# A change to a kernel

A Trainium2 kernel in raw Bass. Each change is traced through the code before it is run; then its result is given, and at the end why.

## The inputs

From the reference program:

~~~python
kernel_name = 'mk_adj_seq_d2_adj_r2_354db5'
~~~

The reference program's inputs, by name, type and shape:

~~~text
x: float32 [16, 512, 128]
adj: int32 [16, 512, 512]
L0_gnn_W1: float32 [128, 128]
L0_gnn_a1: float32 [256, 1]
L0_gnn_W2: float32 [128, 128]
L0_gnn_a2: float32 [256, 1]
L0_gnn_w_ff1: float32 [128, 512]
L0_gnn_b_ff1: float32 [512]
L0_gnn_w_ff2: float32 [512, 128]
L0_gnn_b_ff2: float32 [128]
L0_gnn_g_ln1: float32 [128]
L0_gnn_b_ln1: float32 [128]
L0_gnn_g_ln2: float32 [128]
L0_gnn_b_ln2: float32 [128]
L1_gnn_Wq: float32 [128, 128]
L1_gnn_bq: float32 [128]
L1_gnn_Wk: float32 [128, 128]
L1_gnn_bk: float32 [128]
L1_gnn_Wv: float32 [4, 128, 128]
L1_gnn_bv: float32 [4, 128]
L1_gnn_Wo: float32 [128, 128]
L1_gnn_bo: float32 [128]
L1_gnn_W1: float32 [128, 512]
L1_gnn_b1: float32 [512]
L1_gnn_W2: float32 [512, 128]
L1_gnn_b2: float32 [128]
L1_gnn_g1: float32 [128]
L1_gnn_beta1: float32 [128]
L1_gnn_g2: float32 [128]
L1_gnn_beta2: float32 [128]
~~~

## The kernel

This version passes the check below. Parts that the changes do not touch are left out, as marked.

~~~python
from contextlib import ExitStack
import concourse.bass as bass
from concourse import mybir
F32 = mybir.dt.float32
BF16 = mybir.dt.bfloat16
I32 = mybir.dt.int32
I8 = mybir.dt.int8
ALU = mybir.AluOpType
ACT = mybir.ActivationFunctionType
AX = mybir.AxisListType
P = 128
HEADS = 8
LN_EPS = 1e-5
# ... lines 14 to 19 left out
    def __init__(self, x, ff, rel):
        self.B, self.N, self.D = x.shape
        self.C = self.N // P
        self.F = ff
        self.FC = ff // P
        self.R = rel
        self.DH = self.D // HEADS
        assert self.D == P and self.N == 512 and self.F == 512 and self.DH == 16
def settle(eng, w):
    eng.sem_inc(w["settled"], 1)
COLUMNS = ["L0_gnn_g_ln1", "L0_gnn_b_ln1", "L0_gnn_b_ff2", "L0_gnn_g_ln2", "L0_gnn_b_ln2", "L1_gnn_bo",
           "L1_gnn_g1", "L1_gnn_beta1", "L1_gnn_b2"]
class Preparation:
    def __init__(self, nc, z, w, io, keep, sb, banks, lent):
        def sem(name):
            return keep.enter_context(nc.semaphore("prep_" + name))
        D, R = z.D, z.R
        self.nc, self.z, self.w, self.banks = nc, z, w, banks
# ... lines 38 to 42 left out
        self.rows = sb("rows", [3, NB])
# ... lines 44 to 46 left out
        self.turned, self.copied, self.mult, self.wcat_ready = sem("turned"), sem("copied"), sem("mult"), sem("wcat_ready")
# ... lines 48 to 50 left out
        raw1, raw2, a1_in, a2_in, rows = self.raw1, self.raw2, self.a1_in, self.a2_in, self.rows
# ... lines 52 to 74 left out
        for dst, src in self.late_loads:
            sp.dma_start(dst, src).then_inc(self.late_loaded, 16)
    def gpsimd(self, pool):
        ident, ident_b = self.w["ident"], self.w["ident_b"]
# ... lines 79 to 87 left out
        D, banks = self.z.D, self.banks
        for dst, src in self.loads:
# ... lines 90 to 109 left out
        D, banks, ident = self.z.D, self.banks, self.w["ident"]
# ... lines 111 to 122 left out
        D, R, w = self.z.D, self.z.R, self.w
        rows, rest, part, part2, acc = self.rows, self.rest, self.part, self.part2, self.acc
        count = [0]
        def then(ins):
            count[0] += 1
            ins.then_inc(self.chain, 1)
            dve.wait_ge(self.chain, count[0])
# ... lines 130 to 141 left out
        then(dve.scalar_tensor_tensor(out=acc[:, :], in0=part[:, :], scalar=e[0:3, 1:2], in1=acc[:, :],
                                      op0=ALU.mult, op1=ALU.add))
        then(dve.scalar_tensor_tensor(out=acc[:, :], in0=part2[:, :], scalar=e[0:3, 2:3], in1=acc[:, :],
                                      op0=ALU.mult, op1=ALU.add))
# ... lines 146 to 150 left out
        self.z, self.w, self.xs, self.codes, self.scratch, self.sem = z, w, xs, codes, scratch, sem
        H, N, C, D, R6 = HEADS, z.N, z.C, z.D, 6 * z.DH
        at = [0]
        def take(words, parts=P):
            at[0] += words
            return shared[0:parts, at[0] - words:at[0]]
        self.q_stack0 = take(H * N // 2, R6 + 2).bitcast(BF16).rearrange("p (h n) -> p h n", h=H)
        self.k_stack0 = take(H * N // 2, R6 + 2).bitcast(BF16).rearrange("p (h n) -> p h n", h=H)
        self.x_own, self.y_t = take(N), take(N)
# ... lines 160 to 192 left out
        DH = self.z.DH
# ... lines 194 to 198 left out
        sp.dma_start(self.x_own[:, :], self.xs[:, 0, :, :].rearrange("p c d -> p (c d)")).then_inc(self.sem("x_own"), 16)
# ... lines 200 to 211 left out
        D, w = self.z.D, self.w
# ... lines 213 to 220 left out
        D, DH = self.z.D, self.z.DH
# ... lines 222 to 232 left out
        R6, g, s, hh = 6 * self.z.DH, n // 16, n // 4, n % 4
# ... lines 234 to 237 left out
            pe.wait_ge(self.sem("peak_read"), n - len(banks) + 1)
# ... lines 239 to 241 left out
        g, s, hh = n // 16, n // 4, n % 4
        dve.wait_ge(self.sem("peak_ready"), n + 1)
        dve.tensor_reduce(self.top[g][:, hh, s % 4:s % 4 + 1], banks[n % len(banks)], AX.X, ALU.max,
                          negate=True).then_inc(self.sem("peak_read"), 1)
    def turn_top(self, pe, bank):
        pe.wait_ge(self.sem("peak_read"), 16)
        pe.transpose(bank[0:16, 0:P], self.top[0][:, :, :].rearrange("p h c -> p (h c)"),
                     self.w["ident"][:, :]).then_inc(self.sem("top0_done"), 1)
# ... lines 250 to 262 left out
    rows = stack[6 * 16:6 * 16 + 2, :, :].rearrange("r h n -> r (h n)")
    return eng.dma_start(rows.rearrange("r (a q) -> r a q", q=P), w["ones"][0:2, :].unsqueeze(1).to_broadcast([2, HEADS * 4, P]))
BLOCKS = 6
# ... lines 266 to 268 left out
    count, _, _, N = blocks.shape
# ... lines 270 to 272 left out
def graph_layer(nc, z, w, io, xs, codes, other, general, flagged, shared, first_qk, sem_b, keep):
    with ExitStack() as ctx:
        def sb(name, shape, dt=F32):
            return ctx.enter_context(nc.sbuf_tensor("a_" + name, shape, dt))
        def ps(name, shape, dt=F32):
            return ctx.enter_context(nc.psum_tensor("a_" + name, shape, dt))
        def sem(name):
            return keep.enter_context(nc.semaphore("a_" + name))
        B, N, D, C, FC = z.B, z.N, z.D, z.C, z.FC
# ... lines 282 to 284 left out
        x_t = sb("x_t", [P, N])
# ... lines 286 to 296 left out
        inv = [sb(f"inv{k}", [P, C]) for k in range(2)]
        y = [sb(f"y{k}", [P, C, D]) for k in range(2)]
        stats = [sb(f"stats{k}", [P, C, 6]) for k in range(2)]
        mv = [sb(f"mv{k}", [P, C, 2]) for k in range(2)]
        lnv = [sb(f"lnv{k}", [P, C]) for k in range(2)]
        rstd = [sb(f"rstd{k}", [P, C]) for k in range(2)]
        shift = sb("shift", [P, C])
        h_t = sb("h_t", [P, N])
        y1_t = sb("y1_t", [P, N])
        hid = sb("hid", [P, FC, N])
        pair = ps("pair", [P, 2, 512])
        turn = ps("turn", [P, 512])
        row = [ps(f"row{k}", [P, 512]) for k in range(2)]
        out = ps("out", [P, 512])
        mid = [ps(f"mid{k}", [P, 512]) for k in range(2)]
# ... lines 312 to 320 left out
        x_turned, x_t_ready = sem("x_turned"), sem("x_t_ready")
# ... lines 322 to 332 left out
        summed = [sem(f"summed{k}") for k in range(2)]
        stats_ready = [sem(f"stats_ready{k}") for k in range(2)]
        mv_ready = [sem(f"mv_ready{k}") for k in range(2)]
        ln_done = [sem(f"ln_done{k}") for k in range(2)]
        rstd_ready = [sem(f"rstd_ready{k}") for k in range(2)]
        shift_ready = sem("shift_ready")
        centred = [sem(f"centred{k}") for k in range(2)]
# ... lines 340 to 342 left out
        mid_done, hid_ready = sem("mid_done"), sem("hid_ready")
# ... lines 344 to 347 left out
        ctx.enter_context(nc.allow_non_contiguous_dma(reason="a few hundred values, once"))
        block = ctx.enter_context(nc.Block())
        def steps(eng, step):
            for t in range(4):
                if t == 2:
                    eng.wait_ge(prep.late_loaded, 16 * len(prep.late_loads))
                step(t, True, t >= 1, t >= 2, t >= 3, True)
            with eng.Fori(4, B - 1) as t:
                step(t, True, True, True, True, True)
            step(B - 1, True, True, True, True, False)
# ... lines 358 to 366 left out
        def _(sp):
            def load(t):
                sp.wait_ge(x_turned, t)
                settle(sp, w)
                sp.dma_start(x_in[:, :, :], io["x"][t, :, :].rearrange("(p c) d -> p c d", c=C)).then_inc(x_loaded, 16)
                sp.wait_ge(code_ready, C * t)
                settle(sp, w)
                sp.dma_start(adj_in[:, :, :], io["adj"][t, :, :].rearrange("(p c) j -> p c j", c=C)).then_inc(adj_loaded, 16)
                sp.dma_start(xs[:, t, :, :], io["x"][t, :, :].rearrange("(p c) d -> p c d", c=C)).then_inc(xs_loaded, 16)
            load(0)
            load(1)
            prep.sync(sp)
            with sp.Fori(2, B) as t:
                load(t)
            sp.wait_ge(x_kept, 1)
            sp.wait_ge(scaled[0], B - 1)
            first_qk.move(sp)
# ... lines 384 to 386 left out
            def turn_x(b):
                pe.wait_ge(x_loaded, 16 * b + 16)
                if not (isinstance(b, int) and b < 3):
                    pe.wait_ge(summed[0], b - 2)
                for c in range(C):
                    mm = pe.transpose(turn[:, c * P:(c + 1) * P], x_in[:, c, :], ident[:, :])
                mm.then_inc(x_turned, 1)
# ... lines 394 to 537 left out
                pe.wait_ge(sem_b("x_own"), 16)
# ... lines 539 to 670 left out
            def keep_x(b):
                act.wait_ge(n_turned, b + 1)
                act.wait_ge(summed[0], b + 1)
                act.activation(xs[:, b, :, :].rearrange("p c d -> p (c d)"), mid[1][:, :], ACT.Identity,
                               bias=w["col"]["L0_gnn_b_ln2"], scale=w["col"]["L0_gnn_g_ln2"]).then_inc(x_kept, 1)
# ... lines 676 to 679 left out
            def centre(b):
                act.wait_ge(shift_ready, b + 1)
                act.wait_ge(n_turned, b)
                for c in range(C):
                    act.activation(y[1][:, c, :], mid[0][:, c * P:(c + 1) * P], ACT.Identity, bias=shift[:, c:c + 1],
                                   scale=rstd[1][:, c:c + 1]).then_inc(centred[1], 1)
            def hidden(b, f):
                act.wait_ge(mid_done, FC * b + f + 1)
                act.wait_ge(ff_done, b)
                act.activation(hid[:, f, :], mid[f % 2][:, :], ACT.Relu, bias=w["bff1"][0][:, f:f + 1]).then_inc(hid_ready, 1)
# ... lines 690 to 865 left out
                dve.scalar_tensor_tensor(out=y1_t[:, :], in0=out[:, :], scalar=w["col"]["L0_gnn_b_ff2"], in1=h_t[:, :],
                                         op0=ALU.add, op1=ALU.add).then_inc(summed[1], 1)
# ... lines 868 to 877 left out
        def _(pool):
            def step(t, begin, first, second, feed, more):
                if begin and isinstance(t, int) and t == 0:
                    encode(pool, 0, range(C))
                if second:
                    scale_hw(t - 2)
                if more:
                    if first:
                        pool.wait_ge(scaled[0], t)
                    encode(pool, t + 1, range(C))
                if isinstance(t, int) and t == 3:
                    first_qk.pads(pool)
            def scale_hw(b):
                pool.wait_ge(inv_ready[1], b + 1)
                pool.wait_ge(round2_done, b)
                settle(pool, w)
                pool.tensor_tensor(hw_n[:, :, :], hw[:, :, 0:D], inv[1][:, :].unsqueeze(2).to_broadcast([P, C, D]),
                                   ALU.mult).then_inc(scaled[1], 1)
            prep.gpsimd(pool)
            steps(pool, step)
            for b in range(2):
# ... lines 899 to 905 stand in the diff
        def ps(name, shape, dt=F32):
            return ctx.enter_context(nc.psum_tensor("b_" + name, shape, dt))
        B, N, D, C, H, DH, R = z.B, z.N, z.D, z.C, HEADS, z.DH, z.R
        G, GH = 2, HEADS // 2
        S = G * C
        T = 3 * DH
# ... lines 912 to 917 stand in the diff
        parts, rest = first_qk.parts, first_qk.rest
        val = [first_qk.val0, sb("val1", [P, C, H, 32])]
# ... lines 920 to 926 left out
        o_t = [sb(f"o_t{k}", [P, N]) for k in range(G)]
        inv = [sb(f"inv{k}", [P, C, GH]) for k in range(G)]
        o = first_qk.o
        y = sb("y", [P, C, D])
        o_all_t = y[:, :, :].rearrange("p c d -> p (c d)")
        stats = sb("stats", [P, C, 6])
        mv = sb("mv", [P, C, 2])
        lnv = sb("lnv", [P, C])
        rstd = sb("rstd", [P, C])
        shift = sb("shift", [P, C])
        score = [ps(f"score{k}", [P, 2, N]) for k in range(2)]
# ... lines 938 to 943 stand in the diff
                (3, "late", "turn_o", -1), (4, "early", "v0", 1), (4, "late", "out", -1), (5, "late", "y", -1),
                (6, "early", "v1", 1), (6, "late", "top0", 1), (7, "late", "o0", 0)],
# ... lines 946 to 953 left out
        def reads_before(path, b, name):
            pos = [at[2] for at in ITEMS[path]].index(name)
            def count(turn, end):
                return sum(0 <= t + by < end for t in range(turn + 1)
                           for n, (_, _, _, by) in enumerate(ITEMS[path]) if t < turn or n < pos)
            if isinstance(b, int):
# ... lines 960 to 978 stand in the diff
            eng.wait_ge(flagged, 1)
            flag = eng.value_load(general[0:1, 0:1], min_val=0, max_val=1)
            with eng.If(flag):
# ... lines 982 to 985 left out
        def _(sp):
            def run(path, rels):
# ... lines 988 to 996 left out
                    sp.dma_start(x_own[:, :], xs[:, b, :, :].rearrange("p c d -> p (c d)")).then_inc(sem("x_own"), 16)
# ... lines 998 to 1003 left out
                def turn(b, par):
# ... lines 1005 to 1010 left out
                turns(sp, turn)
                for n in range(2):
# ... lines 1013 to 1018 stand in the diff
            def run(path, rels):
                NR = len(rels)
                def peaks(b, par, s, hh):
# ... lines 1022 to 1028 left out
                    past(pe, sem("peak_read"), (S * b + s) * GH + hh - 1)
# ... lines 1030 to 1045 left out
                def weigh(t, par, s, rel):
# ... lines 1047 to 1050 left out
                    if rel is None:
                        pe.wait_ge(sem("exp_ready"), 2 * (S * b + s) + 2)
                        if isinstance(b, int) and b < 2 and s == 0:
                            pe.wait_ge(sem("pads0"), 2)
                            pe.wait_ge(consts, b if path == 0 else 1)
                        if s == 0 and not (path == 0 and isinstance(b, int) and b == 0):
                            pe.wait_ge(sem("misc_read"), reads_before(path, *((b - 1, "v1") if path == 0 else (b, "v3"))) + 1)
                        if c == 0:
                            past(pe, sem("o_t_ready"), G * b + g)
# ... lines 1060 to 1067 stand in the diff
                                       start=(c == 0 and rel is None), stop=(c == C - 1 and rel == NR - 1))
                    mm.then_inc(sem("weighed" if rel is None else "picked_used"), 1)
                def item(t, name, by):
# ... lines 1071 to 1073 left out
                    past(pe, sem("misc_read"), reads_before(path, t, name))
# ... lines 1075 to 1078 left out
                        pe.wait_ge(sem("x_own"), 16 * (b + 1))
# ... lines 1080 to 1088 left out
                        pe.wait_ge(sem("peak_read"), (S * b + (g + 1) * C) * GH)
# ... lines 1090 to 1092 left out
                        pe.wait_ge(sem("o_t_ready"), G * b + g + 1)
# ... lines 1094 to 1104 left out
                def turn(b, par):
                    for s in range(S):
# ... lines 1107 to 1119 left out
                        peaks(b, par, s, 3)
                        for name, by in items(path, s, "late"):
                            item(b, name, by)
# ... lines 1123 to 1130 stand in the diff
                NR = len(rels)
                def exps(b, s, u):
# ... lines 1133 to 1140 stand in the diff
                                   scale=float(DH) ** -0.5).then_inc(sem("exp_ready"), 1)
                def keep_o(b, par, s):
                    b, par, s = moved(b, par, s, -2)
                    if not live(b) or s % C != C - 1:
                        return
                    g = s // C
                    act.wait_ge(sem("picked_used"), NR * (S * b + s + 1))
                    act.wait_ge(sem(f"o{g}_done"), b)
                    act.copy(o_t[g][:, :], o_ps[:, :]).then_inc(sem("o_t_ready"), 1)
# ... lines 1150 to 1167 left out
                        last.then_inc(sem("misc_read"), 1)
# ... lines 1169 to 1175 left out
                        act.mul(dval[R - 1][:, c, :, 0:DH], src[:, 0, :, :], -1.0).then_inc(sem("misc_read"), 1)
                    elif name == "turn_o":
                        act.wait_ge(sem("centred"), C * b)
                        act.copy(o_all_t[:, :], misc[:, :]).then_inc(sem("misc_read"), 1)
                    elif name == "y":
                        act.copy(y[:, :, :], misc[:, :].rearrange("p (c d) -> p c d", c=C)).then_inc(sem("misc_read"), 1)
# ... lines 1182 to 1186 left out
                    act.wait_ge(sem("misc_read"), reads_before(path, t, name) + 1)
# ... lines 1188 to 1198 left out
                        act.wait_ge(sem("misc_read"), reads_before(path, t, "qk"[n]) + 1)
# ... lines 1200 to 1202 left out
                        act.wait_ge(sem("mv_ready"), C * b + C)
                        act.activation(lnv[:, :], mv[:, :, 1], ACT.Ln, bias=w["eps"][:, :]).then_inc(sem("ln_done"), 1)
                        act.wait_ge(sem("ln_done"), b + 1)
                        act.wait_ge(sem("centred"), C * b)
                        act.activation(rstd[:, :], lnv[:, :], ACT.Exp, scale=-0.5).then_inc(sem("rstd_ready"), 1)
                def centre(b, chunks):
                    if live(b):
                        act.wait_ge(sem("shift_ready"), b + 1)
                        for c in chunks:
                            act.activation(xs[:, b, c, :], y[:, c, :], ACT.Identity, bias=shift[:, c:c + 1],
                                           scale=rstd[:, c:c + 1]).then_inc(sem("centred"), 1)
                def turn(b, par):
                    for s in range(S):
# ... lines 1216 to 1229 left out
                        if s not in (3, 5):
                            for name, by in items(path, s, "late"):
                                item(b, par, name, by)
                                load_tops(b, par, name, by)
# ... lines 1234 to 1242 stand in the diff
                NR = len(rels)
                def peaks(b, par, s, hh):
                    b, par, s = moved(b, par, s, LEAD)
# ... lines 1246 to 1248 left out
                    dve.wait_ge(sem("peak_ready"), (S * b + s) * GH + hh + 1)
                    if c == 0 and hh == 0:
                        dve.wait_ge(sem(f"top{g}_done"), b)
                    dve.tensor_reduce(top[g][:, hh, c:c + 1], peak[hh % 2][:, :], AX.X, ALU.max,
                                      negate=True).then_inc(sem("peak_read"), 1)
                def pick(b, par, s):
                    b, par, s = moved(b, par, s, -1)
                    if not live(b):
                        return
                    dve.wait_ge(sem("exp_ready"), 2 * (S * b + s) + 2)
                    for rel in range(NR):
# ... lines 1260 to 1273 stand in the diff
                        else:
                            dve.tensor_scalar(mask[rel][:, :, :], codes[:, b, :, :], 0.0, None, ALU.is_lt)\
                               .then_inc(sem("mask_low"), 1)
                            dve.wait_ge(sem("mask_low"), b + 1)
                            dve.scalar_tensor_tensor(out=mask[rel][:, :, :].rearrange("p c n -> p (c n)"),
                                                     in0=codes[:, b, :, :].rearrange("p c n -> p (c n)"), scalar=float(R - 1),
                                                     in1=mask[rel][:, :, :].rearrange("p c n -> p (c n)"),
                                                     op0=ALU.is_gt, op1=ALU.add).then_inc(sem("mask_ready"), 1)
# ... lines 1282 to 1293 left out
                                          ALU.subtract).then_inc(sem("misc_read"), 1)
# ... lines 1295 to 1301 left out
                           .then_inc(sem("misc_read"), 1)
# ... lines 1303 to 1307 left out
                        dve.wait_ge(sem("turn_o_done"), b)
# ... lines 1309 to 1333 left out
                def turn(b, par):
                    for s in range(S):
# ... lines 1336 to 1352 left out
                                masks(b, par)
                        if s == 5:
# ... lines 1355 to 1362 stand in the diff
            pool.memset(val[1][:, :, :, DH:DH + 1], 1.0)
            for k in range(1, R):
                last = pool.memset(dval[k][:, :, :, DH:32], 0.0)
            last.then_inc(consts, 1)
            def run(path, rels):
                NR = len(rels)
                def pick(b, par, s):
                    if not live(b):
                        return
                    past(pool, sem("mask_ready"), 2 * b if path == 0 else b + 1)
                    for rel in range(NR):
# ... lines 1374 to 1380 stand in the diff
                def third_part(b, n):
                    if live(b):
                        pool.wait_ge(sem(f"part1_ready{n}"), b + 1)
                        pool.tensor_tensor(parts[n][:, 2, :], rest[n][:, :], parts[n][:, 1, :],
                                           ALU.subtract).then_inc(sem(f"part2_ready{n}"), 1)
                def turn(b, par):
                    for s in range(S):
                        pick(b, par, s)
                        if s in (1, 4):
# ... lines 1390 to 1547 stand in the diff
                            "g1", "beta1", "g2", "beta2")]
def build(nc, io, out):
    z = Sizes(io["x"], io["L0_gnn_w_ff1"].shape[1], io["L1_gnn_Wv"].shape[0])
    with ExitStack() as keep:
        def sb(name, shape, dt=F32, till=keep):
            return till.enter_context(nc.sbuf_tensor(name, shape, dt))
        xs = sb("xs", [P, z.B, z.C, z.D])
        codes = sb("codes", [P, z.B, z.C, z.N], I8)
        other = sb("other", [P, 1])
        general = sb("general", [1, 1], I32)
        flagged = keep.enter_context(nc.semaphore("flagged"))
        w = {
            "settled": keep.enter_context(nc.semaphore("settled")),
# ... lines 1561 to 1571 left out
        shared = sb("shared", [P, z.B * z.C * (z.D + 4)])
        scratch = nc.dram_tensor("scratch", [2, 2, BLOCKS, z.DH, HEADS, z.N], BF16, kind="Internal").ap()
        made = {}
        def sem(name):
            if name not in made:
                made[name] = keep.enter_context(nc.semaphore("b_" + name))
            return made[name]
        first_qk = FirstQueries(z, w, xs, codes, scratch, shared, sem, sb)
        w["wff1"], w["wff2"] = [None, sb("wff1_1", [P, z.F])], [None, sb("wff2_1", [P, z.FC, z.D])]
        with ExitStack() as first:
            w["wcat"] = sb("wcat", [P, z.D + 4], till=first)
# ... lines 1583 to 1590 stand in the diff
    from concourse.bass_utils import run_bass_kernel_spmd
    nc = bacc.Bacc("TRN2", target_bir_lowering=False, num_devices=1)
    arrays, io = {}, {}
    for name in INPUTS:
        a = np.ascontiguousarray(inputs[name])
        arrays["in_" + name] = a
        io[name] = nc.dram_tensor("in_" + name, a.shape, mybir.dt.from_np(a.dtype), kind="ExternalInput").ap()
# ... lines 1598 to 1601 left out
~~~

## The check

Each version is built for the chip and then run in the instruction-level simulator with its race detector on. The run must end, and the outputs must be finite and agree with the reference within bounds. A version can fail by a data race, a semaphore race, a deadlock, NaN or inf, wrong values, a read of memory that it has not written, or a refusal by the build. The simulator fills memory that was never written with NaN and refuses most reads of bytes that still belong to an earlier tile. The race detector takes semaphore waits and drains, with what follows from them, as order. Queue order serves between TensorE's matmuls and transposes, except in the row-tile case below; on another engine it does not order a compute instruction's write after an earlier compute instruction's read, whatever the distance. It also counts as data races, when nothing orders them, two engines on one PSUM bank and 32-partition quadrant, reads included; two matmuls from different row tiles of one tiling mode into one bank and quadrant; and two Pool instructions in which different Q7 cores both read or both write the same 16 partitions, the cores being counted from each operand's start partition. A wait on an engine's compute instruction covers its earlier compute instructions. Most reads of SBUF or PSUM bytes last written under another tensor's name are refused, padding included.

## Change 1, to the kernel above

~~~diff
--- before.py
+++ after.py
@@ -899,7 +899,7 @@
                 scale_hw(B - 2 + b)
                 for n in range(2):
                     first_qk.third_part(pool, b, n)
-def attention(nc, block, z, w, xs, codes, general, flagged, scratch, first_qk, sem, keep):
+def attention(nc, block, z, w, xs, codes, general, flagged, scratch, first_qk, sem, shared, out, keep):
     with ExitStack() as ctx:
         def sb(name, shape, dt=F32):
             return ctx.enter_context(nc.sbuf_tensor("b_" + name, shape, dt))
@@ -912,6 +912,7 @@
         K = 6 * DH
         LEAD = 6
         POOL_HEADS = 3
+        FREE = 1
         q_stack = [first_qk.q_stack0, sb("q_stack1", [K + 2, H, N], BF16)]
         k_stack = [first_qk.k_stack0, sb("k_stack1", [K + 2, H, N], BF16)]
         x_own, y_t = first_qk.x_own, first_qk.y_t
@@ -938,6 +939,9 @@
         peak = [ps(f"peak{k}", [P, N]) for k in range(2)]
         o_ps = ps("o_ps", [P, N])
         misc = ps("misc", [P, 512])
+        ff = FeedForward(z, w, xs, out, shared,
+                         (score[0][:, 0, :], [score[0][:, 1, :], score[1][:, 0, :], score[1][:, 1, :], peak[0][:, :]],
+                          peak[1][:, :], o_ps[:, :]), sem("centred"), sb, lambda name: keep.enter_context(nc.semaphore("c_" + name)))
         consts = keep.enter_context(nc.semaphore("b_consts"))
         ITEMS = {
             0: [(0, "late", "q", 2), (1, "late", "o1", -1), (2, "late", "top1", 0), (3, "early", "k", 2),
@@ -960,19 +964,26 @@
                 return count(b, B)
             first, each = count(2, 99), count(3, 99) - count(2, 99)
             return b * each + (first - 2 * each)
-        def turns(eng, turn):
+        def turns(eng, turn, last=lambda: None):
             for b in range(2):
                 turn(b, b)
             with eng.Fori(1, B // 2 - 1) as half:
                 for k in range(2):
                     turn(2 * half + k, k)
-            for b in range(B - 2, B + 1):
+            for b in range(B - 2, B):
                 turn(b, b % 2)
+            last()
         def past(eng, sem, value):
             if not isinstance(value, int) or value > 0:
                 eng.wait_ge(sem, value)
         def moved(b, par, s, by):
             return b + (s + by) // S, (par + (s + by) // S) % 2, (s + by) % S
+        def pool_heads(b, s):
+            return POOL_HEADS - (isinstance(b, int) and b == B - 1 and s >= FREE)
+        def pool_picks(steps):
+            return POOL_HEADS * steps - (max(0, steps - S * (B - 1) - FREE) if isinstance(steps, int) else 0)
+        def vector_picks(steps):
+            return (GH - POOL_HEADS) * steps + (max(0, steps - S * (B - 1) - FREE) if isinstance(steps, int) else 0)
         def at_most(value, bound):
             return min(value, bound) if isinstance(value, int) else value
         def both_paths(eng, run):
@@ -1013,6 +1024,7 @@
                     sp.wait_ge(sem(f"parts_out{n}"), 48 * B)
             load_ones(sp, w, k_stack[1]).then_inc(sem("ones_in1"), 16)
             both_paths(sp, run)
+            ff.store_all(sp)
         @block.tensor
         def _(pe):
             ident, ident_b = w["ident"], w["ident_b"]
@@ -1060,8 +1072,9 @@
                         src, v = prob[s % 2], val[par]
                     else:
                         n = NR * (S * b + s) + rel
-                        pe.wait_ge(sem("picked_pool"), POOL_HEADS * (n + 1))
-                        pe.wait_ge(sem("picked_dve"), (GH - POOL_HEADS) * (n + 1))
+                        by_pool = pool_heads(b, s)
+                        pe.wait_ge(sem("picked_pool"), NR * pool_picks(S * b + s) + by_pool * (rel + 1))
+                        pe.wait_ge(sem("picked_dve"), NR * vector_picks(S * b + s) + (GH - by_pool) * (rel + 1))
                         src, v = picked[(NR * s + rel) % 2], dval[par if path == 0 else rel]
                     for hh in range(GH):
                         mm = pe.matmul(o_ps[32 * hh:32 * hh + 32, :], v[:, c, GH * g + hh, :], src[:, hh, :],
@@ -1123,8 +1136,44 @@
                 def weigh_picked(b, par, s):
                     for rel in range(NR):
                         weigh(b, par, s, rel)
-                turns(pe, turn)
+                def last():
+                    weigh_picked(B, 0, 0)
+                    weigh(B, 0, 0, None)
+                    pe.wait_ge(sem("peak_read"), S * B * GH)
+                    ff.turn_x(pe, 0)
+                    ff.up(pe, 0, 0)
+                    weigh_picked(B, 0, 1)
+                    pe.wait_ge(sem("misc_read"), reads_before(path, B, "o1"))
+                turns(pe, turn, last)
             both_paths(pe, run)
+            ff.turn_x(pe, 1)
+            ff.second(pe, 0)
+            pe.wait_ge(sem("o_t_ready"), G * B)
+            for c in range(C):
+                mm = pe.transpose(misc[:, c * P:(c + 1) * P], o_t[1][:, c * P:(c + 1) * P], ident[:, :])
+            mm.then_inc(sem("o1_done"), 1)
+            ff.up(pe, 1, 1)
+            pe.wait_ge(sem("last_read"), 1)
+            for c in range(C):
+                mm = pe.transpose(misc[:, c * P:(c + 1) * P], o[:, c, :], ident[:, :])
+            mm.then_inc(sem("turn_o_done"), 1)
+            ff.turn_back(pe, 0)
+            ff.turn_x(pe, 2)
+            ff.second(pe, 1)
+            pe.wait_ge(sem("last_read"), 2)
+            pe.matmul(misc[:, :], w["wo"][:, :], o_all_t[:, :], start=True, stop=True).then_inc(sem("out_done"), 1)
+            ff.up(pe, 2, 0)
+            pe.wait_ge(sem("last_read"), 3)
+            for c in range(C):
+                mm = pe.transpose(misc[:, c * P:(c + 1) * P], y_t[:, c * P:(c + 1) * P], ident[:, :])
+            mm.then_inc(sem("y_done"), 1)
+            ff.turn_back(pe, 1)
+            ff.tensor_step(pe, 3, 1)
+            with pe.Fori(2, B // 2) as half:
+                for k in range(2):
+                    ff.tensor_step(pe, 2 * half + k, k)
+            ff.second(pe, B - 1)
+            ff.turn_back(pe, B - 1)
         @block.scalar
         def _(act):
             def run(path, rels):
@@ -1133,8 +1182,8 @@
                     if not live(b):
                         return
                     if u == 0:
-                        past(act, sem("picked_pool"), POOL_HEADS * NR * (S * b + s - 1))
-                        past(act, sem("picked_dve"), (GH - POOL_HEADS) * NR * (S * b + s - 1))
+                        past(act, sem("picked_pool"), NR * pool_picks(S * b + s - 1))
+                        past(act, sem("picked_dve"), NR * vector_picks(S * b + s - 1))
                         past(act, sem("weighed"), S * b + s - 1)
                     act.wait_ge(sem(f"score_ready{u}"), S * b + s + 1)
                     act.activation(prob[s % 2][:, 2 * u:2 * u + 2, :], score[u][:, :, :], ACT.Exp,
@@ -1234,9 +1283,36 @@
                         if s == 0:
                             centre(b - 2, (2, 3))
                         if s == 7:
-                            centre(b - 1, range(C) if isinstance(b, int) and b == B else (0, 1))
-                turns(act, turn)
+                            centre(b - 1, (0, 1))
+                def last():
+                    keep_o(B, 0, 0)
+                    centre(B - 2, (2, 3))
+                    ff.keep_x(act, 0, 0)
+                    ff.hidden(act, 0)
+                    keep_o(B, 0, 1)
+                turns(act, turn, last)
             both_paths(act, run)
+            for n in range(2):
+                act.wait_ge(sem(f"parts_out{n}"), 48 * B)
+            ff.keep_x(act, 1, 1)
+            ff.hidden(act, 1)
+            act.wait_ge(sem("centred"), C * (B - 1))
+            act.wait_ge(sem("turn_o_done"), B)
+            act.copy(o_all_t[:, :], misc[:, :]).then_inc(sem("last_read"), 1)
+            ff.keep_x(act, 2, 0)
+            ff.hidden(act, 2)
+            act.wait_ge(sem("y_done"), B)
+            act.copy(y[:, :, :], misc[:, :].rearrange("p (c d) -> p c d", c=C)).then_inc(sem("last_read"), 1)
+            ff.keep_x(act, 3, 1)
+            ff.hidden(act, 3)
+            act.wait_ge(sem("shift_ready"), B)
+            for c in range(C):
+                act.activation(xs[:, B - 1, c, :], y[:, c, :], ACT.Identity, bias=shift[:, c:c + 1],
+                               scale=rstd[:, c:c + 1]).then_inc(sem("centred"), 1)
+            with act.Fori(2, B // 2) as half:
+                for k in range(2):
+                    ff.keep_x(act, 2 * half + k, k)
+                    ff.hidden(act, 2 * half + k)
         @block.vector
         def _(dve):
             def run(path, rels):
@@ -1260,14 +1336,14 @@
                         n = NR * (S * b + s) + rel
                         past(dve, sem("picked_used"), n - 1)
                         m = mask[par if path == 0 else rel][:, s % C, :]
-                        for hh in range(POOL_HEADS, GH):
+                        for hh in range(pool_heads(b, s), GH):
                             dve.tensor_tensor(picked[(NR * s + rel) % 2][:, hh, :], prob[s % 2][:, hh, :], m,
                                               ALU.mult).then_inc(sem("picked_dve"), 1)
                 def masks(b, par):
                     if not live(b):
                         return
-                    past(dve, sem("picked_pool"), POOL_HEADS * NR * S * b)
-                    past(dve, sem("picked_dve"), (GH - POOL_HEADS) * NR * S * b)
+                    past(dve, sem("picked_pool"), NR * pool_picks(S * b))
+                    past(dve, sem("picked_dve"), NR * vector_picks(S * b))
                     for rel, code in enumerate(rels):
                         if code is not None:
                             dve.tensor_scalar(mask[rel][:, :, :], codes[:, b, :, :], code, None, ALU.is_equal)
@@ -1355,8 +1431,58 @@
                             norm_stats(b)
                         if s == 6:
                             shifts(b - 1)
-                turns(dve, turn)
+                def last():
+                    ff.take(dve, 0)
+                    pick(B, 0, 0)
+                turns(dve, turn, last)
             both_paths(dve, run)
+            ff.take(dve, 1)
+            ff.take(dve, 2)
+            ff.add(dve, 0, 0)
+            src = misc[:, :].rearrange("p (c h k) -> p c h k", c=C, h=GH)
+            dve.wait_ge(sem("turn_o_done"), B - 1)
+            dve.wait_ge(sem("o1_done"), B)
+            dve.reciprocal(inv[1][:, :, :], src[:, :, :, DH]).then_inc(sem("inv_ready1"), 1)
+            dve.wait_ge(sem("inv_ready1"), B)
+            dve.tensor_tensor(o[:, :, GH * DH:].rearrange("p c (h d) -> p c h d", h=GH), src[:, :, :, 0:DH],
+                              inv[1][:, :, :].unsqueeze(3).to_broadcast([P, C, GH, DH]), ALU.mult).then_inc(sem("last_read"), 1)
+            ff.norm(dve, 0)
+            ff.take(dve, 3)
+            ff.add(dve, 1, 1)
+            dve.wait_ge(sem("y_done"), B - 1)
+            dve.wait_ge(sem("out_done"), B)
+            dve.scalar_tensor_tensor(out=y_t[:, :], in0=misc[:, :], scalar=w["col"]["L1_gnn_bo"],
+                                     in1=xs[:, B - 1, :, :].rearrange("p c d -> p (c d)"),
+                                     op0=ALU.add, op1=ALU.add).then_inc(sem("last_read"), 1)
+            ff.norm(dve, 1)
+            ff.take(dve, 4)
+            ff.add(dve, 2, 0)
+            dve.wait_ge(sem("shift_ready"), B - 1)
+            dve.wait_ge(sem("last_read"), 4)
+            for c in range(C):
+                dve.bn_stats(stats[:, c, :], y[:, c, :]).then_inc(sem("stats_ready"), 1)
+            dve.wait_ge(sem("stats_ready"), C * B)
+            for c in range(C):
+                dve.bn_aggr(mv[:, c, :], stats[:, c, :]).then_inc(sem("mv_ready"), 1)
+            dve.wait_ge(sem("mv_ready"), C * B)
+            dve.wait_ge(sem("centred"), C * (B - 1))
+            ff.inverse_root(dve, ff.last_root, 0, mv, rstd)
+            dve.scalar_tensor_tensor(out=shift[:, :], in0=mv[:, :, 0], scalar=-1.0, in1=rstd[:, :],
+                                     op0=ALU.mult, op1=ALU.mult).then_inc(sem("shift_ready"), 1)
+            ff.norm(dve, 2)
+            ff.take(dve, 5)
+            ff.add(dve, 3, 1)
+            ff.norm(dve, 3)
+            with dve.Fori(2, B // 2 - 1) as half:
+                for k in range(2):
+                    t = 2 * half + k + 1
+                    ff.take(dve, t + 1)
+                    ff.add(dve, t - 1, k)
+                    ff.norm(dve, t - 1)
+            ff.take(dve, B - 1)
+            for b in range(B - 2, B):
+                ff.add(dve, b, b % 2)
+                ff.norm(dve, b)
         @block.gpsimd
         def _(pool):
             pool.memset(val[1][:, :, :, DH + 1:32], 0.0)
@@ -1374,7 +1500,7 @@
                         n = NR * (S * b + s) + rel
                         past(pool, sem("picked_used"), n - 1)
                         m = mask[par if path == 0 else rel][:, s % C, :]
-                        for hh in range(POOL_HEADS):
+                        for hh in range(pool_heads(b, s)):
                             pool.wait_ge(sem("exp_ready"), 2 * (S * b + s) + hh // 2 + 1)
                             pool.tensor_tensor(picked[(NR * s + rel) % 2][:, hh, :], prob[s % 2][:, hh, :], m,
                                                ALU.mult).then_inc(sem("picked_pool"), 1)
@@ -1390,158 +1516,130 @@
                             third_part(b + 2, s // 4)
                 turns(pool, turn)
             both_paths(pool, run)
-        return sem("centred")
-def feed_forward(nc, block, z, w, xs, attended, out, keep):
-    with ExitStack() as ctx:
-        def sb(name, shape, dt=F32):
-            return ctx.enter_context(nc.sbuf_tensor("c_" + name, shape, dt))
-        def ps(name, shape, dt=F32):
-            return ctx.enter_context(nc.psum_tensor("c_" + name, shape, dt))
-        def sem(name):
-            return keep.enter_context(nc.semaphore("c_" + name))
-        ROUNDS = 3
-        ROOT_GUESS = float(0x5F3759DF)
-        B, N, D, C, FC = z.B, z.N, z.D, z.C, z.FC
-        x_own = sb("x_own", [P, C, D])
-        x_t = [sb(f"x_t{k}", [P, N]) for k in range(2)]
-        hid = sb("hid", [P, FC, N])
-        y_t = sb("y_t", [P, N])
-        y = sb("y", [P, C, D])
-        res = sb("res", [P, C, D])
-        stats = sb("stats", [P, C, 6])
-        mv = sb("mv", [P, C, 2])
-        var = sb("var", [P, C])
-        square = sb("square", [P, C])
-        rstd = sb("rstd", [P, C])
-        turn = ps("turn", [P, 512])
-        mid = [ps(f"mid{k}", [P, 512]) for k in range(FC)]
-        down = ps("down", [P, 512])
-        back = ps("back", [P, 512])
-        own, turned, x_t_ready = sem("own"), sem("turned"), sem("x_t_ready")
-        mid_done = [sem(f"mid_done{f}") for f in range(FC)]
-        hid_ready = [sem(f"hid_ready{f}") for f in range(FC)]
-        down_done, summed, backed = sem("down_done"), sem("summed"), sem("backed")
-        stats_ready, mv_ready = sem("stats_ready"), sem("mv_ready")
-        root_step, centred, normed, stored = sem("root_step"), sem("centred"), sem("normed"), sem("stored")
-        def steps(eng, step):
-            step(0, 0, True, False)
-            step(1, 1, True, True)
-            with eng.Fori(1, B // 2) as half:
-                for k in range(2):
-                    step(2 * half + k, k, True, True)
-            step(B, 0, False, True)
-        @block.sync
-        def _(sp):
-            def store(b):
-                sp.wait_ge(normed, b + 1)
-                settle(sp, w)
-                sp.dma_start(out[b, :, :].rearrange("(p c) d -> p c d", c=C), res[:, :, :]).then_inc(stored, 16)
-            store(0)
-            with sp.Fori(1, B) as b:
-                store(b)
-            sp.wait_ge(stored, 16 * B)
-        @block.tensor
-        def _(pe):
-            def step(t, par, first, second):
-                if first:
-                    pe.wait_ge(own, t + 1)
-                    pe.wait_ge(x_t_ready, t)
-                    for c in range(C):
-                        mm = pe.transpose(turn[:, c * P:(c + 1) * P], x_own[:, c, :], w["ident"][:, :])
-                    mm.then_inc(turned, 1)
-                if second:
-                    pe.wait_ge(summed, t - 1)
-                    for f in range(FC):
-                        pe.wait_ge(hid_ready[f], t)
-                        mm = pe.matmul(down[:, :], w["wff2"][1][:, f, :], hid[:, f, :], start=(f == 0), stop=(f == FC - 1))
-                    mm.then_inc(down_done, 1)
-                if first:
-                    pe.wait_ge(x_t_ready, t + 1)
-                    for f in range(FC):
-                        pe.wait_ge(hid_ready[f], t)
-                        pe.matmul(mid[f][:, :], w["wff1"][1][:, f * P:(f + 1) * P], x_t[par][:, :],
-                                  start=True, stop=True).then_inc(mid_done[f], 1)
-                if second:
-                    pe.wait_ge(summed, t)
-                    pe.wait_ge(centred, C * (t - 1))
-                    for c in range(C):
-                        mm = pe.transpose(back[:, c * P:(c + 1) * P], y_t[:, c * P:(c + 1) * P], w["ident"][:, :])
-                    mm.then_inc(backed, 1)
-            steps(pe, step)
-        @block.scalar
-        def _(act):
-            def step(t, par, first, second):
-                if first:
-                    act.wait_ge(turned, t + 1)
-                    act.wait_ge(mid_done[FC - 1], t)
-                    if not (isinstance(t, int) and t == 0):
-                        act.wait_ge(summed, t - 1)
-                    act.activation(x_t[par][:, :], turn[:, :], ACT.Identity, bias=w["col"]["L1_gnn_beta1"],
-                                   scale=w["col"]["L1_gnn_g1"]).then_inc(x_t_ready, 1)
-                    for f in range(FC):
-                        act.wait_ge(mid_done[f], t + 1)
-                        act.activation(hid[:, f, :], mid[f][:, :], ACT.Gelu, bias=w["bff1"][1][:, f:f + 1]).then_inc(hid_ready[f], 1)
-            steps(act, step)
-        @block.vector
-        def _(dve):
-            def inverse_root(b):
-                each = 2 + 3 * ROUNDS
-                n = [0]
-                def then(ins):
-                    n[0] += 1
-                    ins.then_inc(root_step, 1)
-                    dve.wait_ge(root_step, each * b + n[0])
-                then(dve.tensor_scalar(var[:, :], mv[:, :, 1], LN_EPS, None, ALU.add))
-                then(dve.tensor_scalar(rstd[:, :].bitcast(I32), var[:, :].bitcast(I32), -0.5, ROOT_GUESS, ALU.mult, ALU.add))
-                for _ in range(ROUNDS):
-                    then(dve.tensor_tensor(square[:, :], rstd[:, :], rstd[:, :], ALU.mult))
-                    then(dve.scalar_tensor_tensor(out=square[:, :], in0=square[:, :], scalar=-0.5, in1=var[:, :],
-                                                  op0=ALU.mult, op1=ALU.mult))
-                    then(dve.scalar_tensor_tensor(out=rstd[:, :], in0=square[:, :], scalar=1.5, in1=rstd[:, :],
-                                                  op0=ALU.add, op1=ALU.mult))
-            def take(t):
-                dve.wait_ge(attended, C * t + C)
-                dve.wait_ge(turned, t)
-                dve.tensor_copy(x_own[:, :, :], xs[:, t, :, :]).then_inc(own, 1)
-            def step(t, par, first, second):
-                if second:
-                    b = t - 1
-                    dve.wait_ge(down_done, t)
-                    dve.wait_ge(x_t_ready, t)
-                    dve.wait_ge(backed, b)
-                    dve.scalar_tensor_tensor(out=y_t[:, :], in0=down[:, :], scalar=w["col"]["L1_gnn_b2"], in1=x_t[1 - par][:, :],
-                                             op0=ALU.add, op1=ALU.add).then_inc(summed, 1)
-                    dve.wait_ge(backed, t)
-                    for c in range(C):
-                        dve.bn_stats(stats[:, c, :], back[:, c * P:(c + 1) * P]).then_inc(stats_ready, 1)
-                    dve.wait_ge(stats_ready, C * t)
-                    settle(dve, w)
-                    for c in range(C):
-                        dve.bn_aggr(mv[:, c, :], stats[:, c, :]).then_inc(mv_ready, 1)
-                    dve.wait_ge(mv_ready, C * t)
-                    for c in range(C):
-                        dve.scalar_tensor_tensor(out=y[:, c, :], in0=back[:, c * P:(c + 1) * P], scalar=mv[:, c, 0:1], in1=w["ln"][:, 0, :],
-                                                 op0=ALU.subtract, op1=ALU.mult).then_inc(centred, 1)
-                    inverse_root(b)
-                    dve.wait_ge(centred, C * t)
-                    dve.wait_ge(stored, 16 * b)
-                    for c in range(C):
-                        last = dve.scalar_tensor_tensor(out=res[:, c, :], in0=y[:, c, :], scalar=rstd[:, c:c + 1],
-                                                        in1=w["ln"][:, 1, :], op0=ALU.mult, op1=ALU.add)
-                    last.then_inc(normed, 1)
-            take(0)
-            take(1)
-            take(2)
-            step(1, 1, True, True)
-            with dve.Fori(1, B // 2 - 1) as half:
-                for k in range(2):
-                    t = 2 * half + k
-                    take(t + 1)
-                    step(t, k, True, True)
-            take(B - 1)
-            step(B - 2, 0, True, True)
-            step(B - 1, 1, True, True)
-            step(B, 0, False, True)
+class FeedForward:
+    ROUNDS = 3
+    ROOT_GUESS = float(0x5F3759DF)
+    def __init__(self, z, w, xs, out, shared, banks, attended, sb, sem):
+        self.z, self.w, self.xs, self.out, self.attended = z, w, xs, out, attended
+        N, C, D, FC = z.N, z.C, z.D, z.FC
+        at = [0]
+        def take(words):
+            at[0] += words
+            return shared[:, at[0] - words:at[0]]
+        def rows(flat):
+            return flat.rearrange("p (c d) -> p c d", c=C)
+        self.hid = take(FC * N).rearrange("p (f n) -> p f n", f=FC)
+        self.y_t, self.y, self.res, x_t0 = take(N), rows(take(C * D)), rows(take(C * D)), take(N)
+        self.x_own = rows(take(C * D))
+        take(N)
+        self.x_t = [x_t0, take(N)]
+        self.stats, self.mv = sb("c_stats", [P, C, 6]), sb("c_mv", [P, C, 2])
+        self.var, self.square, self.rstd = sb("c_var", [P, C]), sb("c_square", [P, C]), sb("c_rstd", [P, C])
+        self.turn, self.mid, self.down, self.back = banks
+        self.own, self.turned, self.x_t_ready = sem("own"), sem("turned"), sem("x_t_ready")
+        self.mid_done = [sem(f"mid_done{f}") for f in range(FC)]
+        self.hid_ready = [sem(f"hid_ready{f}") for f in range(FC)]
+        self.down_done, self.summed, self.backed = sem("down_done"), sem("summed"), sem("backed")
+        self.stats_ready, self.mv_ready = sem("stats_ready"), sem("mv_ready")
+        self.root_step, self.last_root = sem("root_step"), sem("last_root")
+        self.centred, self.normed, self.stored = sem("centred"), sem("normed"), sem("stored")
+    def store(self, sp, b):
+        sp.wait_ge(self.normed, b + 1)
+        settle(sp, self.w)
+        sp.dma_start(self.out[b, :, :].rearrange("(p c) d -> p c d", c=self.z.C), self.res[:, :, :]).then_inc(self.stored, 16)
+    def store_all(self, sp):
+        self.store(sp, 0)
+        with sp.Fori(1, self.z.B) as b:
+            self.store(sp, b)
+        sp.wait_ge(self.stored, 16 * self.z.B)
+    def turn_x(self, pe, t):
+        pe.wait_ge(self.x_t_ready, t)
+        pe.wait_ge(self.own, t + 1)
+        for c in range(self.z.C):
+            mm = pe.transpose(self.turn[:, c * P:(c + 1) * P], self.x_own[:, c, :], self.w["ident"][:, :])
+        mm.then_inc(self.turned, 1)
+    def up(self, pe, t, par):
+        pe.wait_ge(self.x_t_ready, t + 1)
+        for f in range(self.z.FC):
+            pe.wait_ge(self.hid_ready[f], t)
+            pe.matmul(self.mid[f], self.w["wff1"][1][:, f * P:(f + 1) * P], self.x_t[par][:, :],
+                      start=True, stop=True).then_inc(self.mid_done[f], 1)
+    def second(self, pe, b):
+        FC = self.z.FC
+        pe.wait_ge(self.summed, b)
+        for f in range(FC):
+            pe.wait_ge(self.hid_ready[f], b + 1)
+            mm = pe.matmul(self.down, self.w["wff2"][1][:, f, :], self.hid[:, f, :], start=(f == 0), stop=(f == FC - 1))
+        mm.then_inc(self.down_done, 1)
+    def turn_back(self, pe, b):
+        C = self.z.C
+        pe.wait_ge(self.centred, C * b)
+        pe.wait_ge(self.summed, b + 1)
+        for c in range(C):
+            mm = pe.transpose(self.back[:, c * P:(c + 1) * P], self.y_t[:, c * P:(c + 1) * P], self.w["ident"][:, :])
+        mm.then_inc(self.backed, 1)
+    def tensor_step(self, pe, t, par):
+        self.turn_x(pe, t)
+        self.second(pe, t - 1)
+        self.up(pe, t, par)
+        self.turn_back(pe, t - 1)
+    def keep_x(self, act, t, par):
+        act.wait_ge(self.mid_done[self.z.FC - 1], t)
+        if not (isinstance(t, int) and t == 0):
+            act.wait_ge(self.summed, t - 1)
+        act.wait_ge(self.turned, t + 1)
+        act.activation(self.x_t[par][:, :], self.turn, ACT.Identity, bias=self.w["col"]["L1_gnn_beta1"],
+                       scale=self.w["col"]["L1_gnn_g1"]).then_inc(self.x_t_ready, 1)
+    def hidden(self, act, t):
+        for f in range(self.z.FC):
+            act.wait_ge(self.mid_done[f], t + 1)
+            act.activation(self.hid[:, f, :], self.mid[f], ACT.Gelu, bias=self.w["bff1"][1][:, f:f + 1]).then_inc(self.hid_ready[f], 1)
+    def take(self, dve, t):
+        dve.wait_ge(self.turned, t)
+        dve.wait_ge(self.attended, self.z.C * (t + 1))
+        dve.tensor_copy(self.x_own[:, :, :], self.xs[:, t, :, :]).then_inc(self.own, 1)
+    def add(self, dve, b, par):
+        dve.wait_ge(self.x_t_ready, b + 1)
+        dve.wait_ge(self.backed, b)
+        dve.wait_ge(self.down_done, b + 1)
+        dve.scalar_tensor_tensor(out=self.y_t[:, :], in0=self.down, scalar=self.w["col"]["L1_gnn_b2"], in1=self.x_t[par][:, :],
+                                 op0=ALU.add, op1=ALU.add).then_inc(self.summed, 1)
+    def inverse_root(self, dve, done, b, mv, rstd):
+        each = 2 + 3 * self.ROUNDS
+        var, square = self.var, self.square
+        n = [0]
+        def then(ins):
+            n[0] += 1
+            ins.then_inc(done, 1)
+            dve.wait_ge(done, each * b + n[0])
+        then(dve.tensor_scalar(var[:, :], mv[:, :, 1], LN_EPS, None, ALU.add))
+        then(dve.tensor_scalar(rstd[:, :].bitcast(I32), var[:, :].bitcast(I32), -0.5, self.ROOT_GUESS, ALU.mult, ALU.add))
+        for _ in range(self.ROUNDS):
+            then(dve.tensor_tensor(square[:, :], rstd[:, :], rstd[:, :], ALU.mult))
+            then(dve.scalar_tensor_tensor(out=square[:, :], in0=square[:, :], scalar=-0.5, in1=var[:, :],
+                                          op0=ALU.mult, op1=ALU.mult))
+            then(dve.scalar_tensor_tensor(out=rstd[:, :], in0=square[:, :], scalar=1.5, in1=rstd[:, :],
+                                          op0=ALU.add, op1=ALU.mult))
+    def norm(self, dve, b):
+        C, w = self.z.C, self.w
+        dve.wait_ge(self.backed, b + 1)
+        for c in range(C):
+            dve.bn_stats(self.stats[:, c, :], self.back[:, c * P:(c + 1) * P]).then_inc(self.stats_ready, 1)
+        dve.wait_ge(self.stats_ready, C * (b + 1))
+        settle(dve, w)
+        for c in range(C):
+            dve.bn_aggr(self.mv[:, c, :], self.stats[:, c, :]).then_inc(self.mv_ready, 1)
+        dve.wait_ge(self.mv_ready, C * (b + 1))
+        for c in range(C):
+            dve.scalar_tensor_tensor(out=self.y[:, c, :], in0=self.back[:, c * P:(c + 1) * P], scalar=self.mv[:, c, 0:1],
+                                     in1=w["ln"][:, 0, :], op0=ALU.subtract, op1=ALU.mult).then_inc(self.centred, 1)
+        self.inverse_root(dve, self.root_step, b, self.mv, self.rstd)
+        dve.wait_ge(self.centred, C * (b + 1))
+        dve.wait_ge(self.stored, 16 * b)
+        for c in range(C):
+            last = dve.scalar_tensor_tensor(out=self.res[:, c, :], in0=self.y[:, c, :], scalar=self.rstd[:, c:c + 1],
+                                            in1=w["ln"][:, 1, :], op0=ALU.mult, op1=ALU.add)
+        last.then_inc(self.normed, 1)
 INPUTS = ["x", "adj"] + ["L0_gnn_" + n for n in (
     "W1", "a1", "W2", "a2", "w_ff1", "b_ff1", "w_ff2", "b_ff2", "g_ln1", "b_ln1", "g_ln2", "b_ln2")] + [
     "L1_gnn_" + n for n in ("Wq", "bq", "Wk", "bk", "Wv", "bv", "Wo", "bo", "W1", "b1", "W2", "b2",
@@ -1583,8 +1681,7 @@
             w["wff1"][0], w["wff2"][0] = sb("wff1_0", [P, z.F], till=first), sb("wff2_0", [P, z.FC, z.D], till=first)
             graph_layer(nc, z, w, io, xs, codes, other, general, flagged, shared, first_qk, sem, keep)
         with nc.Block() as block:
-            normed = attention(nc, block, z, w, xs, codes, general, flagged, scratch, first_qk, sem, keep)
-            feed_forward(nc, block, z, w, xs, normed, out, keep)
+            attention(nc, block, z, w, xs, codes, general, flagged, scratch, first_qk, sem, shared, out, keep)
 def kernel(**inputs):
     import numpy as np
     from concourse import bacc
~~~

### Trace

1. The hunks, in order.
- `attention` gains `shared, out`, and `FREE = 1` appears. `FeedForward` is built on score/peak/o_ps banks and on `shared`.
- `turns` drops turn B and calls `last()`. `pool_heads`, `pool_picks` and `vector_picks` replace the fixed counts.
- SP gains `ff.store_all`. PE gains `last()` plus a hand-written tail on `misc` and the ff banks.
- PE, ACT and DVE picked counts change. ACT and DVE gain `last()` and tails, with the new semaphores `last_read`, `c_last_root` and `c_own`.
- Pool's head count changes. `feed_forward` becomes a class, and `build` calls attention only.

2. Does the ff carving of `shared` hit live data? `hid` is words 0..2047, the place of `q_stack0`. `y_t, y, res, x_t0` fill 2048..4095, the place of `k_stack0`. `x_own` is 4096..4607, the same words as attention's `x_own`. Attention's `y_t`, 4608..5119, is skipped, and `x_t[1]` is 5120..5631. Batch B-1 has parity 1 and uses the second stacks. PE's last scores on stack 0 precede `up(0,0)` in its queue, and ACT writes `hid` only after `mid_done[f] >= 1`. The owner of 5120 onward is left out; ACT waits `parts_out` 48·B before `keep_x(act, 1, 1)`. All are views of the one tensor `shared`, so the name rule is met. The printed lines show no clash.

3. PSUM. ff `turn` is score[0] half 0, `mid` is score[0] half 1, both score[1] halves and peak[0]; `down` is peak[1] and `back` is o_ps. The offsets at the top of `weigh` are left out. The replayed calls imply that `weigh(B, 0, 0, None)` is step 7 of B-1, whose `exp_ready` wait of 2·S·B ends all score reads. `pe.wait_ge(sem("peak_read"), S * B * GH)` ends the peak reads. `back` is first written after `o_t_ready` G·B, hence after ACT's copy of o_ps. These close.

4. Picked counts. For b = B-1, s = 0, Pool takes 3 heads; for s = 1..7 it takes 2 and Vector takes 2. For steps = S(B-1)+s, `pool_picks` is 3·steps minus max(0, s-1). At s = 1 it subtracts 0, at s = 2 it subtracts 1, matching one reduced step. `vector_picks` adds the same amount. PE adds `by_pool * (rel + 1)` within the step. Turns inside Fori end at B-3, so no symbolic index enters the reduced range. Counts agree.

5. Can `last_read` be met by different increments? Increment 1 is DVE's multiply. PE waits for 1 and raises `turn_o_done` to B, after which ACT adds the second. PE waits for 2 and raises `out_done`, after which DVE adds the third. PE waits for 3 and raises `y_done`, after which ACT adds the fourth. Each follows the former by a wait, so there is no semaphore race.

6. Deadlock in the tail. `take(0)` gives own 1, then turned 1, x_t_ready 1, mids and hid_ready 1. `take(1)` needs turned 1, and `take(2)` needs turned 2, from `turn_x(1)`. `add(0)` needs down_done 1 from `second(0)`. `norm(0)` needs backed 1, which PE gives after `last_read` 1, already issued by DVE before `norm(0)`. `take(3)` needs turned 3 from `turn_x(2)`; `add(1)` needs down_done 2. `norm(1)` needs backed 2, given after `last_read` 3. `take(4)` and `add(2)` need `tensor_step(3)`'s first parts; DVE's `last_read` 4 comes from ACT before `keep_x(3)`. `take(5)` needs turned 5 from `tensor_step(4)`, whose own >= 5 is met. No cycle.

7. Scratch reuse by the attention norm: `var` and `square` serve both roots, but every instruction in `then` is waited on, so the earlier reads are over. `rstd` is rewritten after `centred` C(B-1), and `mv` after `shift_ready` B-1. Closed.

8. Does the DVE loop call each `take` once? Before it: takes 0, 1, 2, 3, 4, 5 and adds 0, 1, 2, 3. The loop is `dve.Fori(2, B // 2 - 1)` with `t = 2 * half + k + 1`.
- First trip: half = 2, k = 0, t = 5: `take(6)`, `add(4, 0)`, `norm(4)`.
- Next: k = 1, t = 6: `take(7)`, `add(5, 1)`.
- Last, the end being exclusive: half = B/2-2, k = 1, t = B-2: `take(B-1)`, `add(B-3, 1)`, `norm(B-3)`.
The end is indeed exclusive: PE's `pe.Fori(2, B // 2)` must stop at t = B-1. With B = 16 as an illustration, half runs 2..6 and takes run 6..15.
After the loop stands `ff.take(dve, B - 1)` once more. The removed code's loop ended with `take(B-2)`, so there this line was needed; here it is a second copy of batch B-1.

9. Is the second copy ordered against PE's read? It waits `turned >= B-1`, met by `turn_x(B-2)`, and `attended >= C*B`, met by ACT's last centring. The first `take(B-1)` had raised `own` to B. PE's `turn_x(B-1)` waits `own >= B` and `x_t_ready >= B-1`, then transposes `x_own` into `turn` and only then raises `turned` to B. On DVE, between the two takes, come `add(B-3)` with `down_done >= B-2` and `norm(B-3)` with `backed >= B-2`. The latter is `turn_back(B-3)`, the end of `tensor_step(B-2)`, just before `turn_x(B-1)`. `stored >= 16*(B-3)` concerns SP only. Nothing waits for `turned >= B`.

10. Could something else order it? PE waits for `own >= B`, not B+1, so the second copy is not before the read either. A PE read and a DVE write of the same words of `shared` are therefore unordered on every run. The bytes written are equal, so values would stay right, but the detector counts accesses. If the loop were empty (B = 6) the line would be needed, but then `shared` has 6·528 = 3168 words, fewer than the 5632 carved. B must be at least 11, so the loop runs.

11. The rest: `add(B-2)` and `add(B-1)` wait down_done B-1 and B, supplied by PE's last `tensor_step` and `second(B-1)`. SP stores B results. The surplus `own` increment blocks nobody. New SBUF tiles are 176 bytes per partition, against a larger removed set.

12. Forecast: banks, counts and the wait chain hold. The certain fault is the repeated `ff.take(dve, B - 1)`, whose write to ff `x_own` races PE's transpose of batch B-1. A data race is expected, with no earlier failure seen.

Verdict before the run: it fails with a data race (chance of passing: 4 in 100).

### Result

The version failed with a data race.

~~~text
RaceCondition: Single-core race (core 0)
WRITE(shared) without proper synchronization with prior op READ(shared) which is PE instruction #4094, but this WRITE is only synchronized with PE instructions through #4093.
Prior Instruction I-7894 :  PE Matmult wait:S[c_own]>=R[PE_tmp_7891] out=[dt.float32@b_score0_set:[[1024, 128], [1, 128]]] in=[dt.float32@ident_set:[[128, 128], [1, 128]], dt.float32@shared_set+4096:[[8448, 128], [1, 128]]] start_tensor_calc=True stop_tensor_calc=True is_transpose=True tile_size=(128, 128) tile_position=(0, 0) 
Current Instruction I-12809 : DVE TensorCopy wait:S[b_centred]>=64 out=[dt.float32@shared_set+4096:[[8448, 128], [1, 512]]] in=[dt.float32@xs_set+7680:[[8192, 128], [1, 512]]]  update:S[c_own]++1
~~~

## Trying a fix

Steps 8 to 10 found it. I-12809 is the repeated `ff.take(dve, B - 1)`: its source offset 7680 is batch 15 of 512 words, and its `b_centred` wait is 64. I-7894, PE #4094, is `turn_x` reading `x_own` at 4096 of `shared`. Only #4093 is covered.

~~~diff
--- before.py
+++ after.py
@@ -1480,5 +1480,4 @@
                     ff.add(dve, t - 1, k)
                     ff.norm(dve, t - 1)
-            ff.take(dve, B - 1)
             for b in range(B - 2, B):
                 ff.add(dve, b, b % 2)
~~~

With B = 16 the loop's last trip takes batch 15, so every batch is still copied once and `own` ends at 16, which `turn_x(B-1)` waits for. No later write to `x_own` remains. The two closing `add` and `norm` pairs keep their own waits, so no new deadlock is expected. The risk left is a second race in the last batches or wrong values that the early stop concealed. Chance of passing: 90 in 100.

The patched version passed the check.

The message's order covers every PE instruction through #4093, not that one alone. The run confirms that without the second copy the race is gone and nothing behind it fails in the simulator; the patched version was not run on a chip. The patch cures the fault: the surplus write is gone and no order is added. It gives up no overlap and no part of the change. A DVE wait for `turned >= B` before the copy would also order it, but would keep a useless copy.

## Why change 1 failed

The deciding rule comes from the check: a write must be ordered, by a wait and what follows from it, after an earlier read on another engine. Before the change, the old `feed_forward` ended its loop at `take(B-2)`, so the call after the loop was the only copy of batch B-1, and its wait for `turned` covered the last read of the buffer.

A chip would have the same unordered access, but both copies write equal bytes from `xs`, so harm to the values is unlikely (not run).

The trace in hindsight. The forecast was right. Steps 8 and 9 decided it: the doubled `take(B-1)`, then the missing wait for `turned >= B` on DVE before the second copy (ACT's `keep_x` for batch B-1 does wait for that value). B = 16, used in step 8 only as an illustration, is the real value. Two side remarks are false, and neither bears on the verdict. Step 10 says that the line would be needed if the loop were empty (B = 6), but `ff.take(dve, 5)` before the loop would already be the copy of batch B-1, so the line is surplus there too. Step 1 calls `c_own` a new semaphore, but the removed `feed_forward` already made it with `sem("own")` under the prefix `c_`. Step 3 rested on left-out lines of `weigh`, and step 2 on the left-out owner of the words from 5120. The patched version differs by that one line and passes in the simulator, so the bank reuse, the picked counts, the `last_read` chain and the search for a cycle hold there. This settles nothing about the chip. No second fault was named.

To carry over. When a software-pipelined loop is re-cut so that its index range or offset shifts, list the indices each call takes before, in and after the loop. A peeled call repeated from the old version can write a single buffer again after its reader has been released.
